# Conditioned multi-head graph attention over token groups with softmax and residual

A Trainium2 kernel in raw Bass, and a series of changes to it. Each change is traced through the code, then its result is given.

The kernel handles eight groups of four batches, and each of the five engines runs its own stream, ordered against the others only by semaphores. Sync loads `x_raw`, `x_tok` and `adj_sb`; scalar and Pool split the input into high and low parts; the tensor engine computes features, keys, queries and values through three rotating `big` PSUM banks. For each batch the vector engine adds the bias and takes the maximum, Pool subtracts it, scalar takes the exponential, vector sums and inverts, and Pool writes normalised weights into the `w` ring. The tensor engine transposes these into `wt_ps`, scalar copies them to `wT`, and `attend` accumulates the result that vector combines with `x_tok`. `pipeline` overlaps the attention of group g with the projections of group g + 1, and each ring slot is reused behind a wait that covers its last reader.

## The inputs

The reference program's inputs, by name, type and shape:

~~~text
x: float32 [32, 128, 512]
cond_1024: float32 [32, 512]
mask_BxSxSx11_ik0: int32 [32, 128, 128, 11]
L0_cond_W_self: float32 [512, 1024]
L0_cond_b_self: float32 [512]
L0_cond_w_bias: float32 [11]
L0_cond_b_bias: float32 []
L0_cond_Wq: float32 [2, 512, 512]
L0_cond_bq: float32 [2, 512]
L0_cond_Wk: float32 [2, 512, 512]
L0_cond_bk: float32 [2, 512]
L0_cond_Wout: float32 [2, 16, 32, 512]
L0_cond_bout: float32 [2, 512]
~~~

## The kernel

This version passes the check below.

~~~python
from contextlib import ExitStack
import numpy as np
import concourse.bass as bass
from concourse import mybir
F32 = mybir.dt.float32
F32R = mybir.dt.float32r
I32 = mybir.dt.int32
ALU = mybir.AluOpType
ACT = mybir.ActivationFunctionType
AX_X = mybir.AxisListType.X
P = 128
NEG = -9000000000000000.0
def cond_gat_kernel(nc, xT, x, condT, adj, WvT, WqqT, b_self, w_bias, b_bias, WqT, bq, WkT, bk,
                    WoT, bout, out):
    GROUPS, FC, _, TOK = xT.shape
    B, N, F = x.shape
    D = WqT.shape[0]
    GB = B // GROUPS
    L = w_bias.shape[1]
    M = adj.shape[2] // (GB * D * L)
    MP = 32
    DH = 32
    H = F // DH
    HC = P // DH
    HP = H // 2
    HM = H * M
    SCALE = float(1.0 / np.sqrt(DH))
    assert N == P and F == FC * P and TOK == GB * N and GB == HC and D * 2 * MP == P
    BIG = 3
    U_NZ = 0
    U_SF = 1
    U_K = U_SF + FC
    U_Q = U_K + D
    U_V = U_Q + D * FC
    UNITS = U_V + D
    USES = [len(range(k, UNITS, BIG)) for k in range(BIG)]
    T_RING, W_RING, X_RING, RAW_RING = 3, 2, GB, 2
    with ExitStack() as ctx:
        def sb(name, shape, dt=F32):
            return ctx.enter_context(nc.sbuf_tensor(name, shape, dt))
        def sem(name):
            return ctx.enter_context(nc.semaphore(name))
        wv_hi, wv_lo = sb("wv_hi", [P, FC, F], F32R), sb("wv_lo", [P, FC, F], F32R)
        wq_hi = [sb(f"wq_hi{d}", [P, FC, F], F32R) for d in range(D)]
        wq_lo = [sb(f"wq_lo{d}", [P, FC, F], F32R) for d in range(D)]
        wk = sb("wk", [P, D, FC, F])
        wo = sb("wo", [P, D, FC, F])
        cond_hilo = sb("cond_hilo", [P, F], F32R)
        bself_c = sb("bself_c", [P, FC])
        bq_c = sb("bq_c", [P, D, FC])
        bk_c = sb("bk_c", [P, D, FC])
        bout_r = sb("bout_r", [P, D, F])
        wb_r = sb("wb_r", [P, L])
        bb_r = sb("bb_r", [P, 1])
        ident = sb("ident", [P, P])
        ident_r = sb("ident_r", [P, P], F32R)
        ones_r = sb("ones_r", [P, P], F32R)
        batch_of = sb("batch_of", [P, B])
        x_raw = sb("x_raw", [P, RAW_RING, TOK])
        x_hi, x_lo = sb("x_hi", [P, FC, TOK], F32R), sb("x_lo", [P, FC, TOK], F32R)
        x_tok = sb("x_tok", [P, X_RING, F])
        nz_rows = sb("nz_rows", [P, TOK], F32R)
        sf_hi = [sb(f"sf_hi{p}", [P, FC, TOK], F32R) for p in range(2)]
        sf_lo = [sb(f"sf_lo{p}", [P, FC, TOK], F32R) for p in range(2)]
        keys = sb("keys", [P, FC, GB, MP])
        qT = sb("qT", [P, D, FC, TOK])
        k_bd = sb("k_bd", [P, D, FC, GB, HC * M])
        v_bd = sb("v_bd", [P, GB, HP, 2 * DH])
        adj_sb = sb("adj_sb", [P, GB * D * M, L], I32)
        prod = sb("prod", [P, GB * D * M // 2, L])
        count = sb("count", [P, GB * D * M])
        label = sb("label", [P, GB * D * M])
        comb = sb("comb", [P, GB, D, M])
        t = [sb(f"t{k}", [P, D * H, M]) for k in range(T_RING)]
        t_max = [sb(f"t_max{k}", [P, D * H]) for k in range(T_RING)]
        t_sum = [sb(f"t_sum{k}", [P, D * H]) for k in range(T_RING)]
        t_inv = [sb(f"t_inv{k}", [P, D * H]) for k in range(T_RING)]
        w = [sb(f"w{k}", [P, HP, D, 2, MP]) for k in range(W_RING)]
        wT = [sb(f"wT{k}", [P, 2, 4, N]) for k in range(W_RING)]
        cond_sb = keys[:].rearrange("p c b m -> p c (b m)")
        stage = [qT[:, d, :, :] for d in range(2)]
        big = [ctx.enter_context(nc.psum_tensor(f"big{k}", [P, 512], F32)) for k in range(BIG)]
        aff = [ctx.enter_context(nc.psum_tensor(f"aff{d}", [P, 512], F32)) for d in range(D)]
        wt_ps = [ctx.enter_context(nc.psum_tensor(f"wt_ps{k}", [P, 512], F32)) for k in range(2)]
        out_ps = ctx.enter_context(nc.psum_tensor("out_ps", [P, 512], F32))
        stage_full = [sem(f"stage_full{k}") for k in range(2)]
        stage_used = [sem(f"stage_used{k}") for k in range(2)]
        small_full = sem("small_full")
        cond_full = sem("cond_full")
        wk_full, wo_full = sem("wk_full"), sem("wo_full")
        consts = sem("consts")
        zeroed = sem("zeroed")
        cond_ready = sem("cond_ready")
        cond_rounded = sem("cond_rounded")
        wv_ready, wq_ready = sem("wv_ready"), sem("wq_ready")
        w_rounded = sem("w_rounded")
        raw_full = [sem(f"raw_full{k}") for k in range(RAW_RING)]
        x_hi_done, x_lo_done = sem("x_hi_done"), sem("x_lo_done")
        nz_done = sem("nz_done")
        big_done = sem("big_done")
        bank_free = [sem(f"bank_free{k}") for k in range(BIG)]
        sf_hi_done, sf_done = sem("sf_hi_done"), sem("sf_done")
        keys_done = sem("keys_done")
        k_done, v_done, q_done = sem("k_done"), sem("v_done"), sem("q_done")
        adj_full = sem("adj_full")
        adj_step, adj_read, comb_done = sem("adj_step"), sem("adj_read"), sem("comb_done")
        aff_done = sem("aff_done")
        t_added, t_maxed, t_shifted, t_exped = sem("t_added"), sem("t_maxed"), sem("t_shifted"), sem("t_exped")
        t_summed, t_inverted = sem("t_summed"), sem("t_inverted")
        w_done = sem("w_done")
        wt_done, wt_copied = sem("wt_done"), sem("wt_copied")
        pv_done, result_done = sem("pv_done"), sem("result_done")
        xtok_full = [sem(f"xtok_full{k}") for k in range(X_RING)]
        stored = [sem(f"stored{k}") for k in range(X_RING)]
        SMALLS = 7
        def pipeline(eng, step):
            with eng.Fori(0, GROUPS // 2 - 1) as i:
                step(i * 2, 0, True)
                step(i * 2 + 1, 1, True)
            step(GROUPS - 2, 0, True)
            step(GROUPS - 1, 1, False)
        block = ctx.enter_context(nc.Block())
        @block.sync
        def _(sp):
            def load_raw(g, c):
                if not (isinstance(g, int) and g == 0 and c < RAW_RING):
                    sp.wait_ge(x_lo_done, g * FC + (c - RAW_RING + 1))
                src = xT[g, c] if isinstance(g, int) else xT[bass.ds(g, 1), c]
                sp.dma_start(x_raw[:, c % RAW_RING, :], src.rearrange("a p t -> (a p) t") if not isinstance(g, int) else src
                             ).then_inc(raw_full[c % RAW_RING], 16)
            def load_adj(g):
                if not (isinstance(g, int) and g == 0):
                    sp.wait_ge(adj_read, g)
                src = adj[g] if isinstance(g, int) else adj[bass.ds(g, 1)].rearrange("a p t -> (a p) t")
                sp.dma_start(adj_sb[:].rearrange("p a l -> p (a l)"), src).then_inc(adj_full, 16)
            sp.dma_start(cond_sb[:, :, 0:B], condT.rearrange("(c p) b -> p c b", p=P)).then_inc(cond_full, 16)
            sp.dma_start(cond_sb[:, :, B:2 * B], condT.rearrange("(c p) b -> p c b", p=P)).then_inc(cond_full, 16)
            sp.dma_start(stage[0], WqqT.rearrange("(c p) f -> p c f", p=P)).then_inc(stage_full[0], 16)
            load_raw(0, 0)
            load_raw(0, 1)
            sp.dma_start(stage[1], WvT.rearrange("(c p) f -> p c f", p=P)).then_inc(stage_full[1], 16)
            load_raw(0, 2)
            load_raw(0, 3)
            sp.dma_start(bself_c[:], b_self).then_inc(small_full, 16)
            sp.dma_start(bq_c[:], bq).then_inc(small_full, 16)
            sp.dma_start(bk_c[:], bk).then_inc(small_full, 16)
            sp.dma_start(bout_r[:, 0, :], bout[0:1, :].partition_broadcast(P)).then_inc(small_full, 16)
            sp.dma_start(bout_r[:, 1, :], bout[1:2, :].partition_broadcast(P)).then_inc(small_full, 16)
            sp.dma_start(wb_r[:], w_bias.partition_broadcast(P)).then_inc(small_full, 16)
            sp.dma_start(bb_r[:], b_bias.partition_broadcast(P)).then_inc(small_full, 16)
            load_adj(0)
            sp.dma_start(wk[:].rearrange("p d c f -> p (d c) f"), WkT.rearrange("d (c p) f -> p (d c) f", p=P)).then_inc(wk_full, 16)
            for d in range(D):
                sp.wait_ge(stage_used[d], 1)
                sp.dma_start(stage[d], WqT[d].rearrange("(c p) f -> p c f", p=P)).then_inc(stage_full[d], 16)
            load_raw(1, 0)
            load_raw(1, 1)
            sp.dma_start(wo[:].rearrange("p d c f -> p (d c) f"), WoT.rearrange("d (c p) f -> p (d c) f", p=P)).then_inc(wo_full, 16)
            load_raw(1, 2)
            load_raw(1, 3)
            def step(g, parity, more):
                for s in range(X_RING):
                    if not isinstance(g, int) or g > 0:
                        sp.wait_ge(stored[s], g * 16)
                    src = x[g * GB + s] if isinstance(g, int) else \
                        x[bass.ds(g * GB + s, 1)].rearrange("a n f -> (a n) f")
                    sp.dma_start(x_tok[:, s, :], src).then_inc(xtok_full[s], 16)
                if more:
                    load_adj(g + 1)
                    if not isinstance(g, int) or g + 2 < GROUPS:
                        for c in range(FC):
                            load_raw(g + 2, c)
                for s in range(X_RING):
                    sp.wait_ge(result_done, g * GB + s + 1)
                    dst = out[g * GB + s] if isinstance(g, int) else \
                        out[bass.ds(g * GB + s, 1)].rearrange("a n f -> (a n) f")
                    sp.dma_start(dst, x_tok[:, s, :]).then_inc(stored[s], 16)
            pipeline(sp, step)
            for s in range(X_RING):
                sp.wait_ge(stored[s], 16 * GROUPS)
        @block.tensor
        def _(pe):
            def bank(g, j):
                k = j % BIG
                if not isinstance(g, int) or g > 0 or j >= BIG:
                    pe.wait_ge(bank_free[k], g * USES[k] + j // BIG)
                return big[k]
            def nonzero_rows(g):
                ps = bank(g, U_NZ)
                for c in range(FC):
                    pe.wait_ge(x_hi_done, g * FC + c + 1)
                    nc.tensor.matmul(ps[:], ones_r[:], x_hi[:, c, :], start=(c == 0), stop=False)
                    pe.wait_ge(x_lo_done, g * FC + c + 1)
                    mm = nc.tensor.matmul(ps[:], ones_r[:], x_lo[:, c, :], start=False, stop=(c == FC - 1))
                mm.then_inc(big_done, 1)
            def three_pass(ps, w_hi, w_lo, a_hi, a_lo, o, last):
                cols = slice(o * P, (o + 1) * P)
                for c in range(FC):
                    nc.tensor.matmul(ps[:], w_hi[:, c, cols], a_hi[:, c, :], start=(c == 0), stop=False)
                    nc.tensor.matmul(ps[:], w_hi[:, c, cols], a_lo[:, c, :], start=False, stop=False)
                    mm = nc.tensor.matmul(ps[:], w_lo[:, c, cols], a_hi[:, c, :], start=False,
                                          stop=(last and c == FC - 1))
                return mm
            def self_features(g, o):
                ps = bank(g, U_SF + o)
                three_pass(ps, wv_hi, wv_lo, x_hi, x_lo, o, False)
                if o == 0:
                    pe.wait_ge(nz_done, g + 1)
                nc.tensor.matmul(ps[:], cond_hilo[:, o * P:(o + 1) * P], nz_rows[:],
                                 start=False, stop=True).then_inc(big_done, 1)
            def key_rows(g, d):
                ps = bank(g, U_K + d)
                for o in range(FC):
                    for c in range(FC):
                        if o == 0 and d == 0:
                            pe.wait_ge(keys_done, g * FC + c + 1)
                        mm = nc.tensor.matmul(ps[:, o * GB * M:(o + 1) * GB * M], wk[:, d, c, o * P:(o + 1) * P],
                                              keys[:, c, :, 0:M], start=(c == 0), stop=(c == FC - 1))
                mm.then_inc(big_done, 1)
            def value_rows(g, d):
                ps = bank(g, U_V + d)
                for c in range(FC):
                    mm = nc.tensor.matmul(ps[:], keys[:, c, :, :].rearrange("p b m -> p (b m)"), wo[:, d, c, :],
                                          start=(c == 0), stop=(c == FC - 1))
                mm.then_inc(big_done, 1)
            def queries(g, parity, d, o):
                ps = bank(g, U_Q + d * FC + o)
                if d == 0 and o == 0:
                    pe.wait_ge(sf_done, (g + 1) * FC)
                three_pass(ps, wq_hi[d], wq_lo[d], sf_hi[parity], sf_lo[parity], o, True).then_inc(big_done, 1)
            def scores(g, b):
                if b == 0:
                    pe.wait_ge(k_done, (g + 1) * D)
                    pe.wait_ge(q_done, (g + 1) * D * FC)
                if not isinstance(g, int) or g * GB + b > 0:
                    pe.wait_ge(t_added, (g * GB + b) * D)
                for d in range(D):
                    for c in range(FC):
                        mm = nc.tensor.matmul(aff[d][:, c * HC * M:(c + 1) * HC * M],
                                              qT[:, d, c, b * N:(b + 1) * N], k_bd[:, d, c, b, :],
                                              start=True, stop=True)
                mm.then_inc(aff_done, 1)
            def turn_weights(g, b):
                pe.wait_ge(w_done, (g * GB + b + 1) * D)
                for k in range(2):
                    if b > 0:
                        pe.wait_ge(wt_copied, (g * GB + b - 1) * 2 + k + 1)
                    elif k == 0:
                        pe.wait_ge(wt_copied, g * GB * 2)
                    for r in range(4):
                        mm = nc.tensor.transpose(wt_ps[k][:, r * N:(r + 1) * N],
                                                 w[b % W_RING][:, k * 4 + r].rearrange("p d e m -> p (d e m)"),
                                                 ident[:])
                    mm.then_inc(wt_done, 1)
            def attend(g, parity, b):
                if b == 0:
                    pe.wait_ge(v_done, (g + 1) * D)
                if not isinstance(g, int) or g * GB + b > 0:
                    pe.wait_ge(result_done, g * GB + b)
                for c in range(FC):
                    nc.tensor.matmul(out_ps[:, c * P:(c + 1) * P], sf_hi[parity][:, c, b * N:(b + 1) * N],
                                     ident_r[:], start=True, stop=False)
                    nc.tensor.matmul(out_ps[:, c * P:(c + 1) * P], sf_lo[parity][:, c, b * N:(b + 1) * N],
                                     ident_r[:], start=False, stop=False)
                    if c % 2 == 0:
                        pe.wait_ge(wt_copied, (g * GB + b) * 2 + c // 2 + 1)
                    for e in range(2):
                        hp = 2 * c + e
                        mm = nc.tensor.matmul(out_ps[:, hp * 2 * DH:(hp + 1) * 2 * DH], wT[b % W_RING][:, hp // 4, hp % 4, :],
                                              v_bd[:, b, hp, :], start=False, stop=(e == 1))
                mm.then_inc(pv_done, 1)
            pe.wait_ge(cond_full, 32)
            pe.wait_ge(consts, 4)
            pe.wait_ge(stage_full[0], 16)
            for c in range(FC):
                mm = nc.tensor.matmul(out_ps[:], cond_sb[:, c, :], qT[:, 0, c, :], start=(c == 0), stop=(c == FC - 1))
            mm.then_inc(cond_ready, 1)
            nonzero_rows(0)
            pe.wait_ge(wv_ready, 2 * FC)
            pe.wait_ge(cond_rounded, 2)
            for o in range(FC):
                self_features(0, o)
            pe.wait_ge(wk_full, 16)
            for d in range(D):
                key_rows(0, d)
            for d in range(D):
                pe.wait_ge(wq_ready, 2 * FC * (d + 1))
                for o in range(FC):
                    queries(0, 0, d, o)
            pe.wait_ge(wo_full, 16)
            for d in range(D):
                value_rows(0, d)
            def step(g, parity, more):
                n, q = g + 1, 1 - parity
                if more:
                    nonzero_rows(n)
                scores(g, 0)
                if more:
                    self_features(n, 0)
                scores(g, 1)
                if more:
                    self_features(n, 1)
                scores(g, 2)
                if more:
                    self_features(n, 2)
                turn_weights(g, 0)
                if more:
                    self_features(n, 3)
                scores(g, 3)
                if more:
                    key_rows(n, 0)
                attend(g, parity, 0)
                if more:
                    key_rows(n, 1)
                turn_weights(g, 1)
                if more:
                    queries(n, q, 0, 0)
                    queries(n, q, 0, 1)
                attend(g, parity, 1)
                turn_weights(g, 2)
                if more:
                    queries(n, q, 0, 2)
                    queries(n, q, 0, 3)
                attend(g, parity, 2)
                turn_weights(g, 3)
                if more:
                    queries(n, q, 1, 0)
                    queries(n, q, 1, 1)
                attend(g, parity, 3)
                if more:
                    queries(n, q, 1, 2)
                    queries(n, q, 1, 3)
                    value_rows(n, 0)
                    value_rows(n, 1)
            pipeline(pe, step)
        @block.scalar
        def _(act):
            def round_x(g, chunks=range(FC)):
                if 0 in chunks and (not isinstance(g, int) or g > 0):
                    act.wait_ge(big_done, (g - 1) * UNITS + U_SF + FC)
                for c in chunks:
                    act.wait_ge(raw_full[c % RAW_RING], (g * FC // RAW_RING + c // RAW_RING + 1) * 16)
                    nc.scalar.activation(x_hi[:, c, :], x_raw[:, c % RAW_RING, :], ACT.Copy).then_inc(x_hi_done, 1)
            def sf_high(g, parity, o):
                ps = big[(U_SF + o) % BIG]
                act.wait_ge(big_done, g * UNITS + U_SF + o + 1)
                if o == 0 and (not isinstance(g, int) or g > 1):
                    act.wait_ge(pv_done, (g - 1) * GB)
                nc.scalar.activation(sf_hi[parity][:, o, :], ps[:], ACT.Identity,
                                     bias=bself_c[:, o:o + 1]).then_inc(sf_hi_done, 1)
                if o == 0 and (not isinstance(g, int) or g > 0):
                    act.wait_ge(big_done, g * UNITS)
                nc.scalar.activation(keys[:, o, :, :], ps[:].rearrange("p (b n) -> p b n", b=GB)[:, :, 0:MP],
                                     ACT.Identity, bias=bself_c[:, o:o + 1]).then_inc(keys_done, 1)
            def query_out(g, d, o):
                j = U_Q + d * FC + o
                act.wait_ge(big_done, g * UNITS + j + 1)
                if d == 0 and o == 0 and (not isinstance(g, int) or g > 0):
                    act.wait_ge(aff_done, g * GB)
                nc.scalar.activation(qT[:, d, o, :], big[j % BIG][:], ACT.Identity,
                                     bias=bq_c[:, d, o:o + 1]).then_inc(q_done, 1)
                act.wait_ge(q_done, g * D * FC + d * FC + o + 1)
                act.nop().then_inc(bank_free[j % BIG], 1)
            def exponent(g, b):
                act.wait_ge(t_shifted, g * GB + b + 1)
                nc.scalar.activation(t[b % T_RING][:], t[b % T_RING][:], ACT.Exp).then_inc(t_exped, 1)
            def weights_out(g, b):
                if b == 0:
                    act.wait_ge(pv_done, g * GB)
                elif b >= W_RING:
                    act.wait_ge(pv_done, g * GB + b - W_RING + 1)
                for k in range(2):
                    act.wait_ge(wt_done, (g * GB + b) * 2 + k + 1)
                    nc.scalar.activation(wT[b % W_RING][:, k, :, :].rearrange("p r n -> p (r n)"), wt_ps[k][:],
                                         ACT.Copy).then_inc(wt_copied, 1)
            round_x(0)
            act.wait_ge(stage_full[1], 16)
            for c in range(FC):
                nc.scalar.activation(wv_hi[:, c, :], qT[:, 1, c, :], ACT.Copy).then_inc(w_rounded, 1)
            act.wait_ge(small_full, 16 * SMALLS)
            for o in range(FC):
                sf_high(0, 0, o)
            for d in range(D):
                act.wait_ge(stage_full[d], 32)
                for c in range(FC):
                    nc.scalar.activation(wq_hi[d][:, c, :], qT[:, d, c, :], ACT.Copy).then_inc(w_rounded, 1)
            round_x(1)
            act.wait_ge(stage_used[0], 2)
            act.wait_ge(stage_used[1], 2)
            for d in range(D):
                for o in range(FC):
                    query_out(0, d, o)
            def step(g, parity, more):
                n, q = g + 1, 1 - parity
                if more:
                    sf_high(n, q, 0)
                exponent(g, 0)
                if more:
                    sf_high(n, q, 1)
                exponent(g, 1)
                if more:
                    sf_high(n, q, 2)
                weights_out(g, 0)
                exponent(g, 2)
                if more:
                    sf_high(n, q, 3)
                exponent(g, 3)
                weights_out(g, 1)
                ahead = more and (not isinstance(g, int) or g + 2 < GROUPS)
                if more:
                    query_out(n, 0, 0)
                    query_out(n, 0, 1)
                if ahead:
                    round_x(g + 2, [0, 1])
                weights_out(g, 2)
                if more:
                    query_out(n, 0, 2)
                    query_out(n, 0, 3)
                if ahead:
                    round_x(g + 2, [2, 3])
                weights_out(g, 3)
                if more:
                    for o in range(FC):
                        query_out(n, 1, o)
            pipeline(act, step)
        @block.vector
        def _(dve):
            def nonzero(g):
                dve.wait_ge(big_done, g * UNITS + U_NZ + 1)
                sel = batch_of[:, g * GB:(g + 1) * GB] if isinstance(g, int) else batch_of[:, bass.ds(g * GB, GB)]
                nc.vector.scalar_tensor_tensor(
                    out=nz_rows[:].rearrange("p (b n) -> p b n", b=GB),
                    in0=big[U_NZ % BIG][:].rearrange("p (b n) -> p b n", b=GB), scalar=0.0,
                    in1=sel.unsqueeze(2).broadcast_to([P, GB, N]),
                    op0=ALU.not_equal, op1=ALU.mult).then_inc(nz_done, 1)
                dve.wait_ge(nz_done, g + 1)
                dve.nop().then_inc(bank_free[U_NZ % BIG], 1)
            def sf_low(g, parity, o):
                dve.wait_ge(keys_done, g * FC + o + 1)
                nc.vector.scalar_tensor_tensor(out=sf_lo[parity][:, o, :], in0=big[(U_SF + o) % BIG][:],
                                               scalar=bself_c[:, o:o + 1], in1=sf_hi[parity][:, o, :].bitcast(F32),
                                               op0=ALU.add, op1=ALU.subtract).then_inc(sf_done, 1)
                dve.wait_ge(sf_done, g * FC + o + 1)
                dve.nop().then_inc(bank_free[(U_SF + o) % BIG], 1)
            def keys_out(g, d):
                k = (U_K + d) % BIG
                dve.wait_ge(big_done, g * UNITS + U_K + d + 1)
                if d == 0 and (not isinstance(g, int) or g > 0):
                    dve.wait_ge(aff_done, g * GB)
                for j in range(HC):
                    rows = slice(j * DH, (j + 1) * DH)
                    last = nc.vector.tensor_tensor(
                        k_bd[rows, d, :, :, j * M:(j + 1) * M],
                        big[k][rows, 0:FC * GB * M].rearrange("p (c b m) -> p c b m", c=FC, b=GB),
                        bk_c[rows, d, :].unsqueeze(2).unsqueeze(3).broadcast_to([DH, FC, GB, M]), ALU.add)
                last.then_inc(k_done, 1)
                dve.wait_ge(k_done, g * D + d + 1)
                dve.nop().then_inc(bank_free[k], 1)
            def values_out(g, d):
                k = (U_V + d) % BIG
                dve.wait_ge(big_done, g * UNITS + U_V + d + 1)
                if d == 0 and (not isinstance(g, int) or g > 0):
                    dve.wait_ge(pv_done, g * GB)
                for b in range(GB):
                    src = slice(b * MP, (b + 1) * MP)
                    for e in range(2):
                        dst = slice((2 * d + e) * MP, (2 * d + e + 1) * MP)
                        last = nc.vector.tensor_tensor(
                            v_bd[dst, b, :, e * DH:(e + 1) * DH],
                            big[k][src, :].rearrange("p (h e g) -> p h e g", h=HP, e=2)[:, :, e, :],
                            bout_r[src, d, :].rearrange("p (h e g) -> p h e g", h=HP, e=2)[:, :, e, :], ALU.add)
                last.then_inc(v_done, 1)
                dve.wait_ge(v_done, g * D + d + 1)
                dve.nop().then_inc(bank_free[k], 1)
            def bias_and_max(g, b):
                dve.wait_ge(aff_done, g * GB + b + 1)
                if b == 0:
                    dve.wait_ge(w_done, g * GB * D)
                elif b >= T_RING:
                    dve.wait_ge(w_done, (g * GB + b - T_RING + 1) * D)
                if b == 0:
                    dve.wait_ge(comb_done, g + 1)
                for d in range(D):
                    nc.vector.scalar_tensor_tensor(
                        out=tt(g, b, t)[:, d * H:(d + 1) * H, :],
                        in0=aff[d][:, 0:HM].rearrange("p (h m) -> p h m", h=H), scalar=SCALE,
                        in1=comb[:, b, d, :].unsqueeze(1).broadcast_to([P, H, M]),
                        op0=ALU.mult, op1=ALU.add).then_inc(t_added, 1)
                dve.wait_ge(t_added, (g * GB + b + 1) * D)
                nc.vector.tensor_reduce(tt(g, b, t_max)[:], tt(g, b, t)[:], AX_X, ALU.max).then_inc(t_maxed, 1)
            def tt(g, b, ring):
                return ring[b % T_RING]
            def sum_and_invert(g, b):
                dve.wait_ge(t_exped, g * GB + b + 1)
                nc.vector.tensor_reduce(tt(g, b, t_sum)[:], tt(g, b, t)[:], AX_X, ALU.add).then_inc(t_summed, 1)
                dve.wait_ge(t_summed, g * GB + b + 1)
                nc.vector.reciprocal(tt(g, b, t_inv)[:], tt(g, b, t_sum)[:]).then_inc(t_inverted, 1)
            def result(g, b):
                dve.wait_ge(pv_done, g * GB + b + 1)
                dve.wait_ge(xtok_full[b], (g + 1) * 16)
                nc.vector.scalar_tensor_tensor(out=x_tok[:, b, :], in0=out_ps[:], scalar=0.0, in1=x_tok[:, b, :],
                                               op0=ALU.max, op1=ALU.add).then_inc(result_done, 1)
            def combine(g):
                HALF = GB * D * M // 2
                dve.wait_ge(adj_full, (g + 1) * 16)
                nc.vector.tensor_reduce(count[:], adj_sb[:], AX_X, ALU.add).then_inc(adj_step, 1)
                for k in range(2):
                    rng = slice(k * HALF, (k + 1) * HALF)
                    if k:
                        dve.wait_ge(adj_step, g * 7 + 3)
                    mul = nc.vector.tensor_tensor(prod[:], adj_sb[:, rng, :],
                                                  wb_r[:].unsqueeze(1).broadcast_to([P, HALF, L]), ALU.mult)
                    mul.then_inc(adj_step, 1)
                    dve.wait_ge(adj_step, g * 7 + 2 * k + 2)
                    nc.vector.tensor_reduce(label[:, rng], prod[:], AX_X, ALU.add).then_inc(adj_step, 1)
                dve.wait_ge(adj_step, g * 7 + 5)
                dve.nop().then_inc(adj_read, 1)
                nc.vector.tensor_scalar(count[:], count[:], 0.0, NEG, ALU.is_le, ALU.mult).then_inc(adj_step, 1)
                dve.wait_ge(adj_step, g * 7 + 6)
                nc.vector.scalar_tensor_tensor(out=comb[:].rearrange("p b d m -> p (b d m)"), in0=label[:],
                                               scalar=bb_r[:, 0:1], in1=count[:], op0=ALU.add, op1=ALU.add
                                               ).then_inc(adj_step, 1)
                dve.wait_ge(adj_step, g * 7 + 7)
                dve.nop().then_inc(comb_done, 1)
            def low_part(lo, hi, raw, done):
                nc.vector.tensor_tensor(lo, raw, hi.bitcast(F32), ALU.subtract).then_inc(done, 1)
            nc.vector.memset(k_bd[:], 0.0).then_inc(zeroed, 1)
            nc.vector.memset(v_bd[:], 0.0).then_inc(zeroed, 1)
            for k in range(W_RING):
                nc.vector.memset(w[k][:], 0.0).then_inc(zeroed, 1)
            dve.wait_ge(consts, 5)
            dve.wait_ge(zeroed, 2 + W_RING)
            nc.vector.tensor_copy(ident_r[:], ident[:]).then_inc(zeroed, 1)
            nc.vector.tensor_tensor(batch_of[:], ident[:, 0:B], ident[:, B:2 * B], ALU.add).then_inc(zeroed, 1)
            dve.wait_ge(zeroed, 4 + W_RING)
            dve.wait_ge(cond_ready, 1)
            nc.vector.tensor_copy(cond_hilo[:], out_ps[:]).then_inc(cond_rounded, 1)
            dve.wait_ge(cond_rounded, 1)
            nc.vector.tensor_tensor(cond_hilo[B:2 * B, :], out_ps[B:2 * B, :], cond_hilo[B:2 * B, :].bitcast(F32),
                                    ALU.subtract).then_inc(cond_rounded, 1)
            dve.nop().then_inc(stage_used[0], 1)
            for c in range(FC):
                dve.wait_ge(w_rounded, c + 1)
                low_part(wv_lo[:, c, :], wv_hi[:, c, :], qT[:, 1, c, :], wv_ready)
                dve.wait_ge(wv_ready, 2 * c + 1)
                dve.nop().then_inc(wv_ready, 1)
            dve.nop().then_inc(stage_used[1], 1)
            nonzero(0)
            dve.wait_ge(small_full, 16 * SMALLS)
            for o in range(FC):
                sf_low(0, 0, o)
            combine(0)
            for d in range(D):
                keys_out(0, d)
            for d in range(D):
                for c in range(FC):
                    dve.wait_ge(w_rounded, (d + 1) * FC + c + 1)
                    low_part(wq_lo[d][:, c, :], wq_hi[d][:, c, :], qT[:, d, c, :], wq_ready)
                    dve.wait_ge(wq_ready, d * 2 * FC + 2 * c + 1)
                    dve.nop().then_inc(wq_ready, 1)
                dve.nop().then_inc(stage_used[d], 1)
            for d in range(D):
                values_out(0, d)
            def step(g, parity, more):
                n, q = g + 1, 1 - parity
                if more:
                    nonzero(n)
                bias_and_max(g, 0)
                if more:
                    sf_low(n, q, 0)
                bias_and_max(g, 1)
                sum_and_invert(g, 0)
                if more:
                    sf_low(n, q, 1)
                bias_and_max(g, 2)
                sum_and_invert(g, 1)
                if more:
                    sf_low(n, q, 2)
                    sf_low(n, q, 3)
                sum_and_invert(g, 2)
                bias_and_max(g, 3)
                if more:
                    keys_out(n, 0)
                sum_and_invert(g, 3)
                result(g, 0)
                if more:
                    keys_out(n, 1)
                    combine(n)
                for b in range(1, GB):
                    result(g, b)
                if more:
                    for d in range(D):
                        values_out(n, d)
            pipeline(dve, step)
        @block.gpsimd
        def _(pool):
            def x_low(g):
                for c in range(FC):
                    pool.wait_ge(x_hi_done, g * FC + c + 1)
                    nc.gpsimd.tensor_tensor(x_lo[:, c, :], x_raw[:, c % RAW_RING, :], x_hi[:, c, :].bitcast(F32),
                                            ALU.subtract).then_inc(x_lo_done, 1)
            def shift(g, b):
                k = b % T_RING
                pool.wait_ge(t_maxed, g * GB + b + 1)
                nc.gpsimd.tensor_tensor(t[k][:], t[k][:], t_max[k][:].unsqueeze(2).broadcast_to([P, D * H, M]),
                                        ALU.subtract).then_inc(t_shifted, 1)
            def normalise(g, b):
                k = b % T_RING
                pool.wait_ge(t_inverted, g * GB + b + 1)
                if b == 0:
                    pool.wait_ge(wt_done, g * GB * 2)
                elif b >= W_RING:
                    pool.wait_ge(wt_done, (g * GB + b - W_RING + 1) * 2)
                for d in range(D):
                    rng = slice(d * H, (d + 1) * H)
                    nc.gpsimd.tensor_tensor(
                        w[b % W_RING][:, :, d, :, 0:M],
                        t[k][:, rng, :].rearrange("p (a e) m -> p a e m", e=2),
                        t_inv[k][:, rng].rearrange("p (a e) -> p a e", e=2).unsqueeze(3).broadcast_to([P, HP, 2, M]),
                        ALU.mult).then_inc(w_done, 1)
            nc.gpsimd.memset(ident[:], 0.0).then_inc(consts, 1)
            nc.gpsimd.memset(ones_r[:].bitcast(F32), 1.0).then_inc(consts, 1)
            nc.gpsimd.memset(cond_sb[:, :, 2 * B:P], 0.0).then_inc(consts, 1)
            pool.wait_ge(consts, 3)
            nc.gpsimd.affine_select(out=ident[:], in_=ident[:], compare_op=ALU.not_equal, fill=1.0, base=0,
                                    pattern=[[-1, P]], channel_multiplier=1).then_inc(consts, 1)
            pool.wait_ge(consts, 4)
            pool.nop().then_inc(consts, 1)
            x_low(0)
            pool.wait_ge(big_done, U_SF + FC)
            x_low(1)
            pool.wait_ge(zeroed, 2 + W_RING)
            def step(g, parity, more):
                shift(g, 0)
                shift(g, 1)
                normalise(g, 0)
                shift(g, 2)
                normalise(g, 1)
                normalise(g, 2)
                shift(g, 3)
                normalise(g, 3)
                if more and (not isinstance(g, int) or g + 2 < GROUPS):
                    x_low(g + 2)
            pipeline(pool, step)
_GROUPS = 8
def kernel(**inputs):
    import numpy as _np
    import concourse.bacc as _bacc
    from concourse import mybir as _mybir
    from concourse.bass_utils import run_bass_kernel_spmd as _run
    x = _np.asarray(inputs["x"])
    cond = _np.asarray(inputs["cond_1024"])
    adj = _np.asarray(inputs["mask_BxSxSx11_ik0"])
    W_self = _np.asarray(inputs["L0_cond_W_self"])
    b_self = _np.asarray(inputs["L0_cond_b_self"])
    w_bias = _np.asarray(inputs["L0_cond_w_bias"])
    b_bias = _np.asarray(inputs["L0_cond_b_bias"])
    Wq, bq = _np.asarray(inputs["L0_cond_Wq"]), _np.asarray(inputs["L0_cond_bq"])
    Wk, bk = _np.asarray(inputs["L0_cond_Wk"]), _np.asarray(inputs["L0_cond_bk"])
    Wout, bout = _np.asarray(inputs["L0_cond_Wout"]), _np.asarray(inputs["L0_cond_bout"])
    B, N, F = x.shape
    G, GB, M = _GROUPS, B // _GROUPS, 20
    D, L = Wq.shape[0], adj.shape[-1]
    xT = x.reshape(G, GB * N, F // 128, 128).transpose(0, 2, 3, 1)
    adj2 = _np.stack([adj[:, :, :M, :], adj[:, :M, :, :].transpose(0, 2, 1, 3)], axis=2)
    adj2 = adj2.reshape(G, GB, N, D * M * L).transpose(0, 2, 1, 3).reshape(G, N, GB * D * M * L)
    def by_feature(a):
        return _np.moveaxis(a.reshape(*a.shape[:-1], F // 128, 128), -1, 0)
    named = {
        "xT": xT, "x": x, "condT": cond.T, "adj": adj2, "WvT": W_self[:, :F].T, "WqqT": W_self[:, F:].T,
        "b_self": by_feature(b_self), "w_bias": w_bias.reshape(1, L), "b_bias": b_bias.reshape(1, 1),
        "WqT": Wq.transpose(0, 2, 1), "bq": by_feature(bq), "WkT": Wk.transpose(0, 2, 1), "bk": by_feature(bk),
        "WoT": Wout.reshape(D, F, F).transpose(0, 2, 1), "bout": bout,
    }
    nc = _bacc.Bacc("TRN2", target_bir_lowering=False, num_devices=1, dynamic_dma_scratch_size=1024)
    arrays, args = {}, []
    for name, a in named.items():
        a = _np.ascontiguousarray(a)
        arrays[f"in_{name}_dram"] = a
        args.append(nc.dram_tensor(f"in_{name}_dram", a.shape, _mybir.dt.from_np(a.dtype), kind="ExternalInput").ap())
    args.append(nc.dram_tensor("out_dram", (B, N, F), _mybir.dt.float32, kind="ExternalOutput").ap())
    cond_gat_kernel(nc, *args)
    r = _run(nc, [arrays], core_ids=[0])
    return r.results[0]["out_dram"]
~~~

## The check

Each version is built for the chip and then run in the instruction-level simulator with its race detector on. The run must end, and the outputs must be finite and agree with the reference within bounds. A version can fail by a data race (a PSUM bank conflict among them), a semaphore race, a deadlock, NaN or inf, wrong values, a read of memory that it has not written, or a refusal by the build. The simulator fills memory that was never written with NaN and refuses most reads of bytes that still belong to an earlier tile.

## Change 1, to the kernel above

~~~diff
--- before.py
+++ after.py
@@ -114,7 +114,9 @@
         stored = [sem(f"stored{k}") for k in range(X_RING)]
         SMALLS = 7
         def pipeline(eng, step):
-            with eng.Fori(0, GROUPS // 2 - 1) as i:
+            step(0, 0, True)
+            step(1, 1, True)
+            with eng.Fori(1, GROUPS // 2 - 1) as i:
                 step(i * 2, 0, True)
                 step(i * 2 + 1, 1, True)
             step(GROUPS - 2, 0, True)
@@ -245,7 +247,7 @@
                 for k in range(2):
                     if b > 0:
                         pe.wait_ge(wt_copied, (g * GB + b - 1) * 2 + k + 1)
-                    elif k == 0:
+                    elif k == 0 and (not isinstance(g, int) or g > 0):
                         pe.wait_ge(wt_copied, g * GB * 2)
                     for r in range(4):
                         mm = nc.tensor.transpose(wt_ps[k][:, r * N:(r + 1) * N],
@@ -365,7 +367,7 @@
                 act.wait_ge(t_shifted, g * GB + b + 1)
                 nc.scalar.activation(t[b % T_RING][:], t[b % T_RING][:], ACT.Exp).then_inc(t_exped, 1)
             def weights_out(g, b):
-                if b == 0:
+                if b == 0 and (not isinstance(g, int) or g > 0):
                     act.wait_ge(pv_done, g * GB)
                 elif b >= W_RING:
                     act.wait_ge(pv_done, g * GB + b - W_RING + 1)
@@ -474,7 +476,7 @@
                 dve.nop().then_inc(bank_free[k], 1)
             def bias_and_max(g, b):
                 dve.wait_ge(aff_done, g * GB + b + 1)
-                if b == 0:
+                if b == 0 and (not isinstance(g, int) or g > 0):
                     dve.wait_ge(w_done, g * GB * D)
                 elif b >= T_RING:
                     dve.wait_ge(w_done, (g * GB + b - T_RING + 1) * D)
@@ -607,9 +609,7 @@
             def normalise(g, b):
                 k = b % T_RING
                 pool.wait_ge(t_inverted, g * GB + b + 1)
-                if b == 0:
-                    pool.wait_ge(wt_done, g * GB * 2)
-                elif b >= W_RING:
+                if not isinstance(g, int) or g * GB + b >= W_RING:
                     pool.wait_ge(wt_done, (g * GB + b - W_RING + 1) * 2)
                 for d in range(D):
                     rng = slice(d * H, (d + 1) * H)
@@ -664,12 +664,10 @@
     xT = x.reshape(G, GB * N, F // 128, 128).transpose(0, 2, 3, 1)
     adj2 = _np.stack([adj[:, :, :M, :], adj[:, :M, :, :].transpose(0, 2, 1, 3)], axis=2)
     adj2 = adj2.reshape(G, GB, N, D * M * L).transpose(0, 2, 1, 3).reshape(G, N, GB * D * M * L)
-    def by_feature(a):
-        return _np.moveaxis(a.reshape(*a.shape[:-1], F // 128, 128), -1, 0)
     named = {
         "xT": xT, "x": x, "condT": cond.T, "adj": adj2, "WvT": W_self[:, :F].T, "WqqT": W_self[:, F:].T,
-        "b_self": by_feature(b_self), "w_bias": w_bias.reshape(1, L), "b_bias": b_bias.reshape(1, 1),
-        "WqT": Wq.transpose(0, 2, 1), "bq": by_feature(bq), "WkT": Wk.transpose(0, 2, 1), "bk": by_feature(bk),
+        "b_self": b_self, "w_bias": w_bias.reshape(1, L), "b_bias": b_bias.reshape(1, 1),
+        "WqT": Wq.transpose(0, 2, 1), "bq": bq, "WkT": Wk.transpose(0, 2, 1), "bk": bk,
         "WoT": Wout.reshape(D, F, F).transpose(0, 2, 1), "bout": bout,
     }
     nc = _bacc.Bacc("TRN2", target_bir_lowering=False, num_devices=1, dynamic_dma_scratch_size=1024)
~~~

The change runs the first two steps of `pipeline` ahead of the loop, guards several first-group waits, gives `normalise` one wait formula, and passes `b_self`, `bq` and `bk` from the host without `by_feature`. Two things are to be checked: whether the `wt_done` threshold in `normalise` covers the last transpose that read the same `w` slot, and whether the loads of `bself_c`, `bq_c` and `bk_c` match their sources in shape and feature order.

`normalise(g, b)` writes `w[b % W_RING]`, one of two slots. `turn_weights` reads that slot and adds 2 to `wt_done` per batch. Counting batches as q = 4g + b, the slot's last reader is batch q - 2, whose second increment is number 2(q - 1). The new wait asks for `(g * GB + b - W_RING + 1) * 2`, which is that number: 6 at g = 1, b = 0 and 8 at b = 1. Batches 0 and 1 have no earlier reader and skip the wait. This place holds.

`b_self` now arrives as 512 floats in feature order, `bq` and `bk` as 2 × 512. The element counts fit `bself_c` and `bq_c`, and the Trainium skill's page "DMA: Bandwidth & Descriptors" describes a `[128, N/128]` tile loaded from a flat DRAM region. Partition p, column c therefore receives `b_self[4p + c]`.

`sf_high` applies `bias=bself_c[:, o:o + 1]` to feature 128o + p. Partition 1, column 0 needs feature 1 and holds feature 4. `bq_c` and `bk_c` receive flat element 8p + 4d + c, so partitions from 64 up hold only row 1. Features, queries and keys get finite biases of other features, and the outputs are wrong.

Verdict: it gives wrong values.

Result: the version gave wrong values.

~~~text
output 0 (32, 128, 512): relative error 1.026e-01 (under 2e-2 is asked for); farthest at (16, 44, 159): 2.0148541927337646 for 2.549074172973633
~~~

## Change 2, to the kernel above

~~~diff
--- before.py
+++ after.py
@@ -141,9 +141,9 @@
             sp.dma_start(stage[1], WvT.rearrange("(c p) f -> p c f", p=P)).then_inc(stage_full[1], 16)
             load_raw(0, 2)
             load_raw(0, 3)
-            sp.dma_start(bself_c[:], b_self).then_inc(small_full, 16)
-            sp.dma_start(bq_c[:], bq).then_inc(small_full, 16)
-            sp.dma_start(bk_c[:], bk).then_inc(small_full, 16)
+            sp.dma_start(bself_c[:], b_self.rearrange("(c p) -> p c", p=P)).then_inc(small_full, 16)
+            sp.dma_start(bq_c[:], bq.rearrange("d (c p) -> p d c", p=P)).then_inc(small_full, 16)
+            sp.dma_start(bk_c[:], bk.rearrange("d (c p) -> p d c", p=P)).then_inc(small_full, 16)
             sp.dma_start(bout_r[:, 0, :], bout[0:1, :].partition_broadcast(P)).then_inc(small_full, 16)
             sp.dma_start(bout_r[:, 1, :], bout[1:2, :].partition_broadcast(P)).then_inc(small_full, 16)
             sp.dma_start(wb_r[:], w_bias.partition_broadcast(P)).then_inc(small_full, 16)
@@ -243,10 +243,8 @@
             def turn_weights(g, b):
                 pe.wait_ge(w_done, (g * GB + b + 1) * D)
                 for k in range(2):
-                    if b > 0:
+                    if not isinstance(g, int) or g * GB + b > 0:
                         pe.wait_ge(wt_copied, (g * GB + b - 1) * 2 + k + 1)
-                    elif k == 0:
-                        pe.wait_ge(wt_copied, g * GB * 2)
                     for r in range(4):
                         mm = nc.tensor.transpose(wt_ps[k][:, r * N:(r + 1) * N],
                                                  w[b % W_RING][:, k * 4 + r].rearrange("p d e m -> p (d e m)"),
@@ -335,10 +333,10 @@
             pipeline(pe, step)
         @block.scalar
         def _(act):
-            def round_x(g, chunks=range(FC)):
-                if 0 in chunks and (not isinstance(g, int) or g > 0):
+            def round_x(g):
+                if not isinstance(g, int) or g > 0:
                     act.wait_ge(big_done, (g - 1) * UNITS + U_SF + FC)
-                for c in chunks:
+                for c in range(FC):
                     act.wait_ge(raw_full[c % RAW_RING], (g * FC // RAW_RING + c // RAW_RING + 1) * 16)
                     nc.scalar.activation(x_hi[:, c, :], x_raw[:, c % RAW_RING, :], ACT.Copy).then_inc(x_hi_done, 1)
             def sf_high(g, parity, o):
@@ -365,9 +363,7 @@
                 act.wait_ge(t_shifted, g * GB + b + 1)
                 nc.scalar.activation(t[b % T_RING][:], t[b % T_RING][:], ACT.Exp).then_inc(t_exped, 1)
             def weights_out(g, b):
-                if b == 0:
-                    act.wait_ge(pv_done, g * GB)
-                elif b >= W_RING:
+                if not isinstance(g, int) or g * GB + b >= W_RING:
                     act.wait_ge(pv_done, g * GB + b - W_RING + 1)
                 for k in range(2):
                     act.wait_ge(wt_done, (g * GB + b) * 2 + k + 1)
@@ -404,20 +400,17 @@
                 exponent(g, 2)
                 if more:
                     sf_high(n, q, 3)
+                    if not isinstance(g, int) or g + 2 < GROUPS:
+                        round_x(g + 2)
                 exponent(g, 3)
                 weights_out(g, 1)
-                ahead = more and (not isinstance(g, int) or g + 2 < GROUPS)
                 if more:
                     query_out(n, 0, 0)
                     query_out(n, 0, 1)
-                if ahead:
-                    round_x(g + 2, [0, 1])
                 weights_out(g, 2)
                 if more:
                     query_out(n, 0, 2)
                     query_out(n, 0, 3)
-                if ahead:
-                    round_x(g + 2, [2, 3])
                 weights_out(g, 3)
                 if more:
                     for o in range(FC):
@@ -474,9 +467,7 @@
                 dve.nop().then_inc(bank_free[k], 1)
             def bias_and_max(g, b):
                 dve.wait_ge(aff_done, g * GB + b + 1)
-                if b == 0:
-                    dve.wait_ge(w_done, g * GB * D)
-                elif b >= T_RING:
+                if not isinstance(g, int) or g * GB + b >= T_RING:
                     dve.wait_ge(w_done, (g * GB + b - T_RING + 1) * D)
                 if b == 0:
                     dve.wait_ge(comb_done, g + 1)
@@ -607,9 +598,7 @@
             def normalise(g, b):
                 k = b % T_RING
                 pool.wait_ge(t_inverted, g * GB + b + 1)
-                if b == 0:
-                    pool.wait_ge(wt_done, g * GB * 2)
-                elif b >= W_RING:
+                if not isinstance(g, int) or g * GB + b >= W_RING:
                     pool.wait_ge(wt_done, (g * GB + b - W_RING + 1) * 2)
                 for d in range(D):
                     rng = slice(d * H, (d + 1) * H)
@@ -664,12 +653,10 @@
     xT = x.reshape(G, GB * N, F // 128, 128).transpose(0, 2, 3, 1)
     adj2 = _np.stack([adj[:, :, :M, :], adj[:, :M, :, :].transpose(0, 2, 1, 3)], axis=2)
     adj2 = adj2.reshape(G, GB, N, D * M * L).transpose(0, 2, 1, 3).reshape(G, N, GB * D * M * L)
-    def by_feature(a):
-        return _np.moveaxis(a.reshape(*a.shape[:-1], F // 128, 128), -1, 0)
     named = {
         "xT": xT, "x": x, "condT": cond.T, "adj": adj2, "WvT": W_self[:, :F].T, "WqqT": W_self[:, F:].T,
-        "b_self": by_feature(b_self), "w_bias": w_bias.reshape(1, L), "b_bias": b_bias.reshape(1, 1),
-        "WqT": Wq.transpose(0, 2, 1), "bq": by_feature(bq), "WkT": Wk.transpose(0, 2, 1), "bk": by_feature(bk),
+        "b_self": b_self, "w_bias": w_bias.reshape(1, L), "b_bias": b_bias.reshape(1, 1),
+        "WqT": Wq.transpose(0, 2, 1), "bq": bq, "WkT": Wk.transpose(0, 2, 1), "bk": bk,
         "WoT": Wout.reshape(D, F, F).transpose(0, 2, 1), "bout": bout,
     }
     nc = _bacc.Bacc("TRN2", target_bir_lowering=False, num_devices=1, dynamic_dma_scratch_size=1024)
~~~

The change rearranges the bias vectors in their loads, uses one threshold formula per ring wait, and calls an unsplit `round_x(g + 2)` before `exponent(g, 3)`. Two things are to be checked: whether every `raw_full` count that `round_x` awaits can be reached before `exponent(g, 3)` has run, and whether the unified ring thresholds are valid at the loop's first trip, where `g` is a loop expression equal to zero.

On the scalar engine `round_x(g + 2)` now precedes `exponent(g, 3)`. Its chunk 2 needs `load_raw(g + 2, 2)`, which waits for `x_lo_done` at 4(g + 2) + 1. Only `x_low(g + 2)` supplies that count, and Pool reaches it after `normalise(g, 3)`, which needs `t_inverted`, hence `t_exped`, hence `exponent(g, 3)`. At g = 0 the count stands at 8 of 9, so chunks 2 and 3 close a circle: a deadlock for any run.

At g = 0, b = 0 the unified formulas ask -1 of `wt_copied` (k = 0) and `pv_done`, -4 of `w_done` and -2 of `wt_done`. No earlier reader exists there; the code does not show how a negative target is treated, and these waits stand in blocks after the sync block.

The build comes before both. `b_self.rearrange("(c p) -> p c", p=P)` steps 1 across partitions and 128 across the four chunks, so its last dimension is strided. The Trainium skill's page "DMA: Bandwidth & Descriptors" says such a pattern lowers to one descriptor per element, here 512. The weight loads keep `f` last with step 1. The `bself_c` load, the first of three such loads in the first block, is refused before any engine runs.

Verdict: the build refuses it.

Result: the version was refused by the build.

~~~text
ValueError: Your last dimension for in_b_self_dram ap.ap=[[1, 128], [128, 4]] isn't contiguous! This results in O(n) DMAs for 1 element each. Fix or silence with `dma_start(..., allow_slow_non_contiguous=True)` or `with nc.allow_non_contiguous_dma(reason=...)`, which add [1, 1] padding
  line 669, in kernel: cond_gat_kernel(nc, *args)
  line 123, in cond_gat_kernel: @block.sync
  line 144, in _: sp.dma_start(bself_c[:], b_self.rearrange("(c p) -> p c", p=P)).then_inc(small_full, 16)
~~~

## Change 3, to the kernel above

~~~diff
--- before.py
+++ after.py
@@ -114,7 +114,9 @@
         stored = [sem(f"stored{k}") for k in range(X_RING)]
         SMALLS = 7
         def pipeline(eng, step):
-            with eng.Fori(0, GROUPS // 2 - 1) as i:
+            step(0, 0, True)
+            step(1, 1, True)
+            with eng.Fori(1, GROUPS // 2 - 1) as i:
                 step(i * 2, 0, True)
                 step(i * 2 + 1, 1, True)
             step(GROUPS - 2, 0, True)
@@ -243,10 +245,8 @@
             def turn_weights(g, b):
                 pe.wait_ge(w_done, (g * GB + b + 1) * D)
                 for k in range(2):
-                    if b > 0:
+                    if not isinstance(g, int) or g * GB + b > 0:
                         pe.wait_ge(wt_copied, (g * GB + b - 1) * 2 + k + 1)
-                    elif k == 0:
-                        pe.wait_ge(wt_copied, g * GB * 2)
                     for r in range(4):
                         mm = nc.tensor.transpose(wt_ps[k][:, r * N:(r + 1) * N],
                                                  w[b % W_RING][:, k * 4 + r].rearrange("p d e m -> p (d e m)"),
@@ -365,7 +365,7 @@
                 act.wait_ge(t_shifted, g * GB + b + 1)
                 nc.scalar.activation(t[b % T_RING][:], t[b % T_RING][:], ACT.Exp).then_inc(t_exped, 1)
             def weights_out(g, b):
-                if b == 0:
+                if b == 0 and (not isinstance(g, int) or g > 0):
                     act.wait_ge(pv_done, g * GB)
                 elif b >= W_RING:
                     act.wait_ge(pv_done, g * GB + b - W_RING + 1)
@@ -474,7 +474,7 @@
                 dve.nop().then_inc(bank_free[k], 1)
             def bias_and_max(g, b):
                 dve.wait_ge(aff_done, g * GB + b + 1)
-                if b == 0:
+                if b == 0 and (not isinstance(g, int) or g > 0):
                     dve.wait_ge(w_done, g * GB * D)
                 elif b >= T_RING:
                     dve.wait_ge(w_done, (g * GB + b - T_RING + 1) * D)
@@ -607,7 +607,7 @@
             def normalise(g, b):
                 k = b % T_RING
                 pool.wait_ge(t_inverted, g * GB + b + 1)
-                if b == 0:
+                if b == 0 and (not isinstance(g, int) or g > 0):
                     pool.wait_ge(wt_done, g * GB * 2)
                 elif b >= W_RING:
                     pool.wait_ge(wt_done, (g * GB + b - W_RING + 1) * 2)
~~~

The change runs the first two steps of `pipeline` ahead of the loop, guards several first-group waits, and makes `turn_weights` wait on `wt_copied` per bank for every batch. Two things are to be checked: whether each engine still runs every group once, in order and with the right parity, and whether the `wt_copied` threshold covers the last copy out of `wt_ps[k]` before it is overwritten, across group boundaries included.

Every engine's stream calls the same `pipeline`. It now issues `step(0, 0, True)` and `step(1, 1, True)`, then `Fori(1, GROUPS // 2 - 1)` with i = 1 and 2, giving groups 2 to 5, then groups 6 and 7. Each group occurs once, in order, with parity g mod 2. The waits dropped at g = 0 had target `g * GB` times a factor, which is 0, and `b == 0` cannot enter the `elif` branches. With integers 0 and 1 the helpers take their static slices and the same counts, so the first place holds.

`weights_out` copies `wt_ps[0]`, then `wt_ps[1]`, and adds 1 to `wt_copied` for each. With q = 4g + b, the copy of bank k for batch q - 1 is number 2(q - 1) + k + 1, exactly the new target. The Trainium skill's page on PSUM calls the ScalarE queue strict FIFO, so that count includes that copy.

At g = 1, b = 0 the targets are 7 and 8, the copies of group 0's last batch. Batch 0 has no predecessor and skips the wait; the loop starts at g = 2 with target 15. Each bank is drained before its transposes overwrite it.

Verdict: it passes the check.

Result: the version passed the check.

## Change 4, to the kernel above

~~~diff
--- before.py
+++ after.py
@@ -141,9 +141,9 @@
             sp.dma_start(stage[1], WvT.rearrange("(c p) f -> p c f", p=P)).then_inc(stage_full[1], 16)
             load_raw(0, 2)
             load_raw(0, 3)
-            sp.dma_start(bself_c[:], b_self).then_inc(small_full, 16)
-            sp.dma_start(bq_c[:], bq).then_inc(small_full, 16)
-            sp.dma_start(bk_c[:], bk).then_inc(small_full, 16)
+            sp.dma_start(bself_c[:], b_self.rearrange("(c p) -> p c", p=P)).then_inc(small_full, 16)
+            sp.dma_start(bq_c[:], bq.rearrange("d (c p) -> p d c", p=P)).then_inc(small_full, 16)
+            sp.dma_start(bk_c[:], bk.rearrange("d (c p) -> p d c", p=P)).then_inc(small_full, 16)
             sp.dma_start(bout_r[:, 0, :], bout[0:1, :].partition_broadcast(P)).then_inc(small_full, 16)
             sp.dma_start(bout_r[:, 1, :], bout[1:2, :].partition_broadcast(P)).then_inc(small_full, 16)
             sp.dma_start(wb_r[:], w_bias.partition_broadcast(P)).then_inc(small_full, 16)
@@ -245,7 +245,7 @@
                 for k in range(2):
                     if b > 0:
                         pe.wait_ge(wt_copied, (g * GB + b - 1) * 2 + k + 1)
-                    elif k == 0:
+                    elif k == 0 and (not isinstance(g, int) or g > 0):
                         pe.wait_ge(wt_copied, g * GB * 2)
                     for r in range(4):
                         mm = nc.tensor.transpose(wt_ps[k][:, r * N:(r + 1) * N],
@@ -335,10 +335,10 @@
             pipeline(pe, step)
         @block.scalar
         def _(act):
-            def round_x(g, chunks=range(FC)):
-                if 0 in chunks and (not isinstance(g, int) or g > 0):
+            def round_x(g):
+                if not isinstance(g, int) or g > 0:
                     act.wait_ge(big_done, (g - 1) * UNITS + U_SF + FC)
-                for c in chunks:
+                for c in range(FC):
                     act.wait_ge(raw_full[c % RAW_RING], (g * FC // RAW_RING + c // RAW_RING + 1) * 16)
                     nc.scalar.activation(x_hi[:, c, :], x_raw[:, c % RAW_RING, :], ACT.Copy).then_inc(x_hi_done, 1)
             def sf_high(g, parity, o):
@@ -365,9 +365,7 @@
                 act.wait_ge(t_shifted, g * GB + b + 1)
                 nc.scalar.activation(t[b % T_RING][:], t[b % T_RING][:], ACT.Exp).then_inc(t_exped, 1)
             def weights_out(g, b):
-                if b == 0:
-                    act.wait_ge(pv_done, g * GB)
-                elif b >= W_RING:
+                if not isinstance(g, int) or g * GB + b >= W_RING:
                     act.wait_ge(pv_done, g * GB + b - W_RING + 1)
                 for k in range(2):
                     act.wait_ge(wt_done, (g * GB + b) * 2 + k + 1)
@@ -404,20 +402,17 @@
                 exponent(g, 2)
                 if more:
                     sf_high(n, q, 3)
+                    if not isinstance(g, int) or g + 2 < GROUPS:
+                        round_x(g + 2)
                 exponent(g, 3)
                 weights_out(g, 1)
-                ahead = more and (not isinstance(g, int) or g + 2 < GROUPS)
                 if more:
                     query_out(n, 0, 0)
                     query_out(n, 0, 1)
-                if ahead:
-                    round_x(g + 2, [0, 1])
                 weights_out(g, 2)
                 if more:
                     query_out(n, 0, 2)
                     query_out(n, 0, 3)
-                if ahead:
-                    round_x(g + 2, [2, 3])
                 weights_out(g, 3)
                 if more:
                     for o in range(FC):
@@ -474,7 +469,7 @@
                 dve.nop().then_inc(bank_free[k], 1)
             def bias_and_max(g, b):
                 dve.wait_ge(aff_done, g * GB + b + 1)
-                if b == 0:
+                if b == 0 and (not isinstance(g, int) or g > 0):
                     dve.wait_ge(w_done, g * GB * D)
                 elif b >= T_RING:
                     dve.wait_ge(w_done, (g * GB + b - T_RING + 1) * D)
@@ -607,9 +602,7 @@
             def normalise(g, b):
                 k = b % T_RING
                 pool.wait_ge(t_inverted, g * GB + b + 1)
-                if b == 0:
-                    pool.wait_ge(wt_done, g * GB * 2)
-                elif b >= W_RING:
+                if not isinstance(g, int) or g * GB + b >= W_RING:
                     pool.wait_ge(wt_done, (g * GB + b - W_RING + 1) * 2)
                 for d in range(D):
                     rng = slice(d * H, (d + 1) * H)
@@ -664,12 +657,10 @@
     xT = x.reshape(G, GB * N, F // 128, 128).transpose(0, 2, 3, 1)
     adj2 = _np.stack([adj[:, :, :M, :], adj[:, :M, :, :].transpose(0, 2, 1, 3)], axis=2)
     adj2 = adj2.reshape(G, GB, N, D * M * L).transpose(0, 2, 1, 3).reshape(G, N, GB * D * M * L)
-    def by_feature(a):
-        return _np.moveaxis(a.reshape(*a.shape[:-1], F // 128, 128), -1, 0)
     named = {
         "xT": xT, "x": x, "condT": cond.T, "adj": adj2, "WvT": W_self[:, :F].T, "WqqT": W_self[:, F:].T,
-        "b_self": by_feature(b_self), "w_bias": w_bias.reshape(1, L), "b_bias": b_bias.reshape(1, 1),
-        "WqT": Wq.transpose(0, 2, 1), "bq": by_feature(bq), "WkT": Wk.transpose(0, 2, 1), "bk": by_feature(bk),
+        "b_self": b_self, "w_bias": w_bias.reshape(1, L), "b_bias": b_bias.reshape(1, 1),
+        "WqT": Wq.transpose(0, 2, 1), "bq": bq, "WkT": Wk.transpose(0, 2, 1), "bk": bk,
         "WoT": Wout.reshape(D, F, F).transpose(0, 2, 1), "bout": bout,
     }
     nc = _bacc.Bacc("TRN2", target_bir_lowering=False, num_devices=1, dynamic_dma_scratch_size=1024)
~~~

The change rearranges the bias vectors in their loads, rewrites ring waits in `weights_out` and `normalise`, guards two others, and calls an unsplit `round_x(g + 2)` before `exponent(g, 3)`. Two things are to be checked: whether the thresholds on `pv_done` and `wt_done` are valid at the loop's first trip, where `g` is not an int, and whether the refills of `x_raw` that `round_x` awaits can complete before `exponent(g, 3)` has run.

`weights_out` fills `wT[b % W_RING]`, last read by `attend` two batches earlier. At the first trip, g = 0, its `pv_done` targets are -1, 0, 1 and 2 for the four batches; `normalise` asks -2, 0, 2 and 4 of `wt_done`. Batches 0 and 1 have no earlier reader, and batches 2 and 3 name the right one. The code does not show how -1 or -2 is treated, and both waits stand in blocks after the sync block.

In that step `round_x(2)` needs `raw_full[0]` at 96 for chunk 2. `load_raw(2, 2)` supplies it after `x_lo_done` reaches 9; the prologue leaves 8. The ninth comes from `x_low(2)`, behind `normalise(0, 3)` on Pool, which needs `t_inverted` 4, so `t_exped` 4, so `exponent(0, 3)`. That stands behind `round_x(2)` on the scalar engine: a deadlock in a run.

No run begins. The source `b_self.rearrange("(c p) -> p c", p=P)` puts c last, and neighbouring c lie 128 floats apart, so each of its 512 elements is a separate transfer. In raw Bass the builder refuses a last dimension that is not contiguous in a `dma_start` under neither `allow_slow_non_contiguous=True` nor `nc.allow_non_contiguous_dma`, and it meets the `bself_c` load in the sync block, the first one traced. `bq` and `bk` end in the same strided c.

Verdict: the build refuses it.

Result: the version was refused by the build.

~~~text
ValueError: Your last dimension for in_b_self_dram ap.ap=[[1, 128], [128, 4]] isn't contiguous! This results in O(n) DMAs for 1 element each. Fix or silence with `dma_start(..., allow_slow_non_contiguous=True)` or `with nc.allow_non_contiguous_dma(reason=...)`, which add [1, 1] padding
  line 673, in kernel: cond_gat_kernel(nc, *args)
  line 123, in cond_gat_kernel: @block.sync
  line 144, in _: sp.dma_start(bself_c[:], b_self.rearrange("(c p) -> p c", p=P)).then_inc(small_full, 16)
~~~

## Change 5, to the kernel above

~~~diff
--- before.py
+++ after.py
@@ -141,9 +141,9 @@
             sp.dma_start(stage[1], WvT.rearrange("(c p) f -> p c f", p=P)).then_inc(stage_full[1], 16)
             load_raw(0, 2)
             load_raw(0, 3)
-            sp.dma_start(bself_c[:], b_self).then_inc(small_full, 16)
-            sp.dma_start(bq_c[:], bq).then_inc(small_full, 16)
-            sp.dma_start(bk_c[:], bk).then_inc(small_full, 16)
+            sp.dma_start(bself_c[:], b_self.rearrange("(c p) -> p c", p=P)).then_inc(small_full, 16)
+            sp.dma_start(bq_c[:], bq.rearrange("d (c p) -> p d c", p=P)).then_inc(small_full, 16)
+            sp.dma_start(bk_c[:], bk.rearrange("d (c p) -> p d c", p=P)).then_inc(small_full, 16)
             sp.dma_start(bout_r[:, 0, :], bout[0:1, :].partition_broadcast(P)).then_inc(small_full, 16)
             sp.dma_start(bout_r[:, 1, :], bout[1:2, :].partition_broadcast(P)).then_inc(small_full, 16)
             sp.dma_start(wb_r[:], w_bias.partition_broadcast(P)).then_inc(small_full, 16)
@@ -243,10 +243,8 @@
             def turn_weights(g, b):
                 pe.wait_ge(w_done, (g * GB + b + 1) * D)
                 for k in range(2):
-                    if b > 0:
+                    if not isinstance(g, int) or g * GB + b > 0:
                         pe.wait_ge(wt_copied, (g * GB + b - 1) * 2 + k + 1)
-                    elif k == 0:
-                        pe.wait_ge(wt_copied, g * GB * 2)
                     for r in range(4):
                         mm = nc.tensor.transpose(wt_ps[k][:, r * N:(r + 1) * N],
                                                  w[b % W_RING][:, k * 4 + r].rearrange("p d e m -> p (d e m)"),
@@ -335,10 +333,10 @@
             pipeline(pe, step)
         @block.scalar
         def _(act):
-            def round_x(g, chunks=range(FC)):
-                if 0 in chunks and (not isinstance(g, int) or g > 0):
+            def round_x(g):
+                if not isinstance(g, int) or g > 0:
                     act.wait_ge(big_done, (g - 1) * UNITS + U_SF + FC)
-                for c in chunks:
+                for c in range(FC):
                     act.wait_ge(raw_full[c % RAW_RING], (g * FC // RAW_RING + c // RAW_RING + 1) * 16)
                     nc.scalar.activation(x_hi[:, c, :], x_raw[:, c % RAW_RING, :], ACT.Copy).then_inc(x_hi_done, 1)
             def sf_high(g, parity, o):
@@ -410,14 +408,10 @@
                 if more:
                     query_out(n, 0, 0)
                     query_out(n, 0, 1)
-                if ahead:
-                    round_x(g + 2, [0, 1])
                 weights_out(g, 2)
                 if more:
                     query_out(n, 0, 2)
                     query_out(n, 0, 3)
-                if ahead:
-                    round_x(g + 2, [2, 3])
                 weights_out(g, 3)
                 if more:
                     for o in range(FC):
@@ -474,9 +468,7 @@
                 dve.nop().then_inc(bank_free[k], 1)
             def bias_and_max(g, b):
                 dve.wait_ge(aff_done, g * GB + b + 1)
-                if b == 0:
-                    dve.wait_ge(w_done, g * GB * D)
-                elif b >= T_RING:
+                if not isinstance(g, int) or g * GB + b >= T_RING:
                     dve.wait_ge(w_done, (g * GB + b - T_RING + 1) * D)
                 if b == 0:
                     dve.wait_ge(comb_done, g + 1)
@@ -607,9 +599,7 @@
             def normalise(g, b):
                 k = b % T_RING
                 pool.wait_ge(t_inverted, g * GB + b + 1)
-                if b == 0:
-                    pool.wait_ge(wt_done, g * GB * 2)
-                elif b >= W_RING:
+                if not isinstance(g, int) or g * GB + b >= W_RING:
                     pool.wait_ge(wt_done, (g * GB + b - W_RING + 1) * 2)
                 for d in range(D):
                     rng = slice(d * H, (d + 1) * H)
@@ -664,12 +654,10 @@
     xT = x.reshape(G, GB * N, F // 128, 128).transpose(0, 2, 3, 1)
     adj2 = _np.stack([adj[:, :, :M, :], adj[:, :M, :, :].transpose(0, 2, 1, 3)], axis=2)
     adj2 = adj2.reshape(G, GB, N, D * M * L).transpose(0, 2, 1, 3).reshape(G, N, GB * D * M * L)
-    def by_feature(a):
-        return _np.moveaxis(a.reshape(*a.shape[:-1], F // 128, 128), -1, 0)
     named = {
         "xT": xT, "x": x, "condT": cond.T, "adj": adj2, "WvT": W_self[:, :F].T, "WqqT": W_self[:, F:].T,
-        "b_self": by_feature(b_self), "w_bias": w_bias.reshape(1, L), "b_bias": b_bias.reshape(1, 1),
-        "WqT": Wq.transpose(0, 2, 1), "bq": by_feature(bq), "WkT": Wk.transpose(0, 2, 1), "bk": by_feature(bk),
+        "b_self": b_self, "w_bias": w_bias.reshape(1, L), "b_bias": b_bias.reshape(1, 1),
+        "WqT": Wq.transpose(0, 2, 1), "bq": bq, "WkT": Wk.transpose(0, 2, 1), "bk": bk,
         "WoT": Wout.reshape(D, F, F).transpose(0, 2, 1), "bout": bout,
     }
     nc = _bacc.Bacc("TRN2", target_bir_lowering=False, num_devices=1, dynamic_dma_scratch_size=1024)
~~~

The change rearranges the bias vectors in their loads, uses one threshold formula in each of three ring waits, drops `chunks` from `round_x`, and removes its two calls from the scalar engine's `step`. Two things are to be checked: whether `x_hi` is written and `x_hi_done` incremented for every group that `nonzero_rows` and `x_low` await, and whether the unified ring thresholds are valid at the loop's first trip, where `g` is zero.

`x_hi` is written only in `round_x`, which adds 4 to `x_hi_done` per group. With its calls gone from `step`, only `round_x(0)` and `round_x(1)` remain, and the count ends at 8; `ahead` is computed and unused. `x_low(2)` on Pool, closing the first step, waits for 9, and so does `nonzero_rows(2)` on the tensor engine, opening the second. Sync stops too: `load_raw(2, 2)` needs `x_lo_done` at 9, and that count stays at 8. A run would deadlock.

At g = 0, b = 0 the ring formulas ask -1 (k = 0) and 0 (k = 1) of `wt_copied`, -4 of `w_done` and -2 of `wt_done`. No slot has an earlier reader there; the code does not show how a negative target is treated, and these waits stand in blocks after the sync block.

Building precedes running. The load into `bself_c` reads `b_self.rearrange("(c p) -> p c", p=P)`: 128 partitions one float apart, then four chunks 128 floats apart. Its last dimension has step 128, so no two elements form one run, and in raw Bass the builder refuses such a DMA source under neither `allow_slow_non_contiguous=True` nor `nc.allow_non_contiguous_dma`. This is the first of the three rearranged bias loads in `@block.sync`, the first block, so the refusal precedes the missing increments.

Verdict: the build refuses it.

Result: the version was refused by the build.

~~~text
ValueError: Your last dimension for in_b_self_dram ap.ap=[[1, 128], [128, 4]] isn't contiguous! This results in O(n) DMAs for 1 element each. Fix or silence with `dma_start(..., allow_slow_non_contiguous=True)` or `with nc.allow_non_contiguous_dma(reason=...)`, which add [1, 1] padding
  line 670, in kernel: cond_gat_kernel(nc, *args)
  line 123, in cond_gat_kernel: @block.sync
  line 144, in _: sp.dma_start(bself_c[:], b_self.rearrange("(c p) -> p c", p=P)).then_inc(small_full, 16)
~~~
